# A change to a kernel

A Trainium2 kernel in Tile for eight cores. Each change is traced through the code before it is run; then its result is given, and at the end why.

## The inputs

From the reference program:

~~~python
kernel_name = 'mk_sandwich_d1_jaxref_r8_26acef'
~~~

The reference program's inputs, by name, type and shape, before any split over the cores:

~~~text
L0_attn_x: bfloat16 [4, 1024, 128]
L0_attn_Wq: bfloat16 [128, 128]
L0_attn_bq: bfloat16 [128]
L0_attn_Wk: bfloat16 [128, 128]
L0_attn_bk: bfloat16 [128]
L0_attn_Wv: bfloat16 [128, 128]
L0_attn_bv: bfloat16 [128]
L0_attn_Wo: bfloat16 [128, 128]
L0_attn_bo: bfloat16 [128]
L0_attn_rel_key: bfloat16 [256, 8]
L0_ffn_w1_w: bfloat16 [512, 128]
L0_ffn_w1_s: bfloat16 [512]
L0_ffn_w2_w: bfloat16 [512, 128]
L0_ffn_w2_s: bfloat16 [512]
L0_ffn_h1_w: bfloat16 [512, 512]
L0_ffn_h1_s: bfloat16 [512]
L0_ffn_h2_w: bfloat16 [512, 512]
L0_ffn_h2_s: bfloat16 [512]
L0_ffn_w3_w: bfloat16 [128, 512]
L0_ffn_w3_s: bfloat16 [128]
~~~

## The kernel

This version passes the check below. Lines that stand in the diff are not repeated here, as marked.

~~~python
# ... lines 1 to 3 stand in the diff
import concourse.tile as tile
# ... lines 5 to 339 stand in the diff
        ov = out[:, :, :].rearrange("b (k c h a) e -> b c a h k e", k=4, c=2, h=2, a=64)
        for b in range(4):
            for c in range(2):
                eng = nc.sync if c == 0 else nc.scalar
                for h in range(2):
                    eng.dma_start(
# ... lines 346 to 353 stand in the diff
~~~

## The check

Each version is built for the chip and then run in the instruction-level simulator with its race detector on. The run must end, and the outputs must be finite and agree with the reference within bounds. A version can fail by a data race, a semaphore race, a deadlock, NaN or inf, wrong values, a read of memory that it has not written, or a refusal by the build. The simulator fills memory that was never written with NaN and refuses most reads of bytes that still belong to an earlier tile. Tile gives a tile its slot at its first write; tiles of one tag take their slots in the order in which the code first writes them, while other ready work may be reordered; a deadlock over slots is found when the kernel is built.

## Change 1, to the kernel above

~~~diff
--- before.py
+++ after.py
@@ -1,3 +1,4 @@
+import contextlib
 import numpy as np
 import ml_dtypes
 import concourse.bass as bass
@@ -5,335 +6,422 @@
 from concourse import mybir
 from concourse.kernels.custom_comms.mesh import tile_mesh_allgather_device
 FP32 = mybir.dt.float32
+I32 = mybir.dt.int32
 BF16 = mybir.dt.bfloat16
 ACT = mybir.ActivationFunctionType
 ALU = mybir.AluOpType
 SCALE = 8 ** -0.5
 EPS = 1e-5
 TW = 440
+NEG = -1e30
+MAGIC = 0x5F3759DF
+C_ID = 0
+C_EDGE = 128
+C_HM = C_EDGE + 16
+C_DM = C_HM + 8
+C_CM = C_DM + 16
+C_I2 = C_CM + 192
+C_PM = C_I2 + 64
+C_RR = C_PM + 2
+C_W = C_RR + 1024
 def input_shard_spec():
     return {"L0_attn_x": (("core_a", "core_b"), None, None)}
 def _consts():
     p = np.arange(128)
-    ident = (p[:, None] == p[None, :])
-    causal = (p[:, None] <= p[None, :])
-    im = (7 - (p % 64) // 8)[:, None] == np.arange(8)[None, :]
+    q, d = p // 64, p % 8
+    ident = p[:, None] == p[None, :]
+    c = np.arange(128)[None, :]
+    rr = np.concatenate([(q[:, None] == c // 64) & (7 - i == (c % 64) // 8) & (c % 8 == d[:, None]) for i in range(8)], axis=1)
+    e, pp, i2 = p // 64, (p // 8) % 8, p % 8
+    cc = np.arange(8)[None, :]
+    lo = (e[:, None] == 0) & (pp[:, None] == np.maximum(cc - 8 + i2[:, None], 0))
+    hi = (e[:, None] == 1) & (pp[:, None] == cc + i2[:, None])
     hm = ((p // 8) % 8)[:, None] == np.arange(8)[None, :]
-    dm = (p % 8)[:, None] == np.arange(8)[None, :]
-    return np.concatenate([ident, causal, im, hm, dm], axis=1).astype(ml_dtypes.bfloat16)
+    dm = d[:, None] == (np.arange(16) % 8)[None, :]
+    a = p % 64
+    cm = np.where(np.arange(192)[None, :] - 64 > a[:, None], NEG, 0.0)
+    i2m = a[:, None] == np.arange(64)[None, :]
+    pm = ((p // 8) % 2)[:, None] == np.arange(2)[None, :]
+    parts = [ident, lo, hi, hm, dm, cm, i2m, pm, rr]
+    return np.concatenate([np.asarray(t, np.float32) for t in parts], axis=1).astype(ml_dtypes.bfloat16)
 def kernel(tc, ins, outs):
     nc = tc.nc
     x = ins["L0_attn_x"]
+    rel = ins["L0_attn_rel_key"]
     out = outs[0]
     cst = nc.inline_tensor(_consts(), name="cst")
-    pid = nc.partition_id()
-    r = pid % 2
-    import contextlib
     with contextlib.ExitStack() as st:
         cp = st.enter_context(tc.tile_pool(name="cp", bufs=1))
         wk = st.enter_context(tc.tile_pool(name="wk", bufs=4))
         lgp = st.enter_context(tc.tile_pool(name="lgp", bufs=3, space=bass.MemoryType.PSUM))
+        msp = st.enter_context(tc.tile_pool(name="msp", bufs=1, space=bass.MemoryType.PSUM))
         avp = st.enter_context(tc.tile_pool(name="avp", bufs=1, space=bass.MemoryType.PSUM))
-        msp = st.enter_context(tc.tile_pool(name="msp", bufs=1, space=bass.MemoryType.PSUM))
-        drp = st.enter_context(tc.tile_pool(name="drp", bufs=1, space=bass.MemoryType.DRAM))
         def ct(shape, dt, name):
             return cp.tile(shape, dt, name=name)
+        def lg_tile(name):
+            return lgp.tile([128, 2, 512], FP32, name=name, tag="lg")
+        msb = msp.tile([128, 2, 256], FP32, name="msb")
+        avb = avp.tile([128, 2, 8, 17], FP32, name="avb")
+        ms_next = [0]
+        def ms_tile(shape, dt, name):
+            half = msb[:, ms_next[0], :]
+            ms_next[0] = 1 - ms_next[0]
+            if dt == BF16:
+                half = half.bitcast(BF16)
+            n = int(np.prod(shape[1:]))
+            v = half[0:shape[0], 0:n]
+            return v.rearrange("p (a b) -> p a b", a=shape[1]) if len(shape) == 3 else v
         xt = ct([128, 8, 128], BF16, "xt")
         xv = x[0].rearrange("(n p) e -> p n e", p=128)
-        nc.sync.dma_start(out=xt[:, 0:4, :], in_=xv[:, 0:4, :])
-        zraw = ct([8, 256], BF16, "zraw")
-        rel = ins["L0_attn_rel_key"]
-        nc.scalar.dma_start(out=zraw[:], in_=rel[:, :].rearrange("p d -> d p"), allow_slow_non_contiguous=True)
-        C = ct([128, 280], BF16, "C")
-        nc.sync.dma_start(out=C[:], in_=cst[:, :])
-        W = {}
-        for nm in ("Wk", "Wq", "Wv"):
-            W[nm] = ct([128, 128], BF16, nm)
-            nc.sync.dma_start(out=W[nm][:], in_=ins["L0_attn_" + nm][:, :])
+        C = ct([128, C_RR], BF16, "C")
+        W = {nm: ct([128, 128], BF16, nm) for nm in ("Wk", "Wq", "Wv", "Wo")}
+        def ldw(eng, nm):
+            eng.dma_start(out=W[nm][:], in_=ins["L0_attn_" + nm][:, :])
+        T = ct([128, TW], BF16, "T")
+        nc.gpsimd.memset(T[:], 0.0)
+        nc.sync.dma_start(out=xt[:, 0:2, :], in_=xv[:, 0:2, :])
+        nc.scalar.dma_start(out=C[:], in_=cst[:, 0:C_RR])
+        ldw(nc.sync, "Wq")
+        ldw(nc.scalar, "Wk")
+        RR = ct([128, 8, 128], BF16, "RR")
+        nc.scalar.dma_start(out=RR[:].rearrange("p i c -> p (i c)"), in_=cst[:, C_RR:C_W])
+        cols = ct([128, 8], BF16, "cols")
+        def col(i, src, eng):
+            eng.dma_start(out=cols[:, i:i + 1], in_=src)
+            return cols[:, i:i + 1]
+        def vec(nm):
+            return ins[nm][:].rearrange("(p o) -> p o", o=1)
+        bqc = col(0, vec("L0_attn_bq"), nc.gpsimd)
+        bkc = col(1, vec("L0_attn_bk"), nc.gpsimd)
+        r0c = col(2, bass.AP(tensor=rel, offset=0, ap=[[0, 16], [1, 8], [1, 1]]), nc.gpsimd)
+        A = ct([128, 2, 2, 64], BF16, "A")
+        nc.sync.dma_start(out=xt[:, 2:4, :], in_=xv[:, 2:4, :])
+        nc.sync.dma_start(out=A[:, 0], in_=bass.AP(tensor=rel, offset=0, ap=[[8, 128], [0, 2], [1, 64]]))
+        nc.sync.dma_start(out=A[0:120, 1], in_=bass.AP(tensor=rel, offset=1024, ap=[[8, 120], [0, 2], [1, 64]]))
+        Eg = ct([128, 8], BF16, "Eg")
+        nc.gpsimd.dma_start(out=Eg[0:64, :], in_=bass.AP(tensor=rel, offset=0, ap=[[8, 8], [0, 8], [1, 8]]))
+        nc.gpsimd.dma_start(out=Eg[64:128, :], in_=bass.AP(tensor=rel, offset=1984, ap=[[8, 8], [0, 8], [1, 8]]))
+        ldw(nc.scalar, "Wv")
         nc.sync.dma_start(out=xt[:, 4:8, :], in_=xv[:, 4:8, :])
-        ident = C[:, 0:128]
-        imask = C[:, 256:264]
-        hmask = C[:, 264:272]
-        dmask = C[:, 272:280]
-        cm = ct([128, 64], BF16, "cm")
-        nc.scalar.dma_start(out=cm[:], in_=cst[:, bass.ds(r * 64 + 128, 64)])
-        def col(name, src):
-            t = ct([128, 1], BF16, name)
-            nc.gpsimd.dma_start(out=t[:], in_=src)
-            return t
-        bkc = col("bkc", ins["L0_attn_bk"][:].rearrange("(p o) -> p o", o=1))
-        bqc = col("bqc", ins["L0_attn_bq"][:].rearrange("(p o) -> p o", o=1))
-        r0c = ct([128, 1], BF16, "r0c")
-        nc.gpsimd.dma_start(out=r0c[:], in_=bass.AP(tensor=rel, offset=0, ap=[[0, 16], [1, 8], [1, 1]]))
-        bqB = ct([128, 128], BF16, "bqB")
-        nc.gpsimd.dma_start(out=bqB[:], in_=bass.AP(tensor=ins["L0_attn_bq"], offset=0, ap=[[0, 128], [1, 128]]))
-        bvc = col("bvc", ins["L0_attn_bv"][:].rearrange("(p o) -> p o", o=1))
-        bob = ct([128, 128], BF16, "bob")
-        nc.gpsimd.dma_start(out=bob[:], in_=bass.AP(tensor=ins["L0_attn_bo"], offset=0, ap=[[0, 128], [1, 128]]))
-        Wo = ct([128, 128], BF16, "Wo")
-        nc.sync.dma_start(out=Wo[:], in_=ins["L0_attn_Wo"][:, :])
-        WoP = ct([64, 2, 128], BF16, "WoP")
-        wov = ins["L0_attn_Wo"][:, :].rearrange("(c q d) e -> q c d e", c=8, q=2, d=8)
-        for q in range(2):
-            nc.sync.dma_start(out=WoP[:, q, :], in_=wov[q].rearrange("c d e -> (c d) e")) if False else [
-                nc.sync.dma_start(
-                    out=WoP[:, q, :],
-                    in_=bass.AP(tensor=ins["L0_attn_Wo"], offset=q * 8 * 128, ap=[[16 * 128, 8], [128, 8], [1, 128]]),
-                )
-            ]
+        ldw(nc.sync, "Wo")
+        pid = nc.partition_id()
+        r = pid % 2
+        ident = C[:, C_ID:C_ID + 128]
+        hmask = C[:, C_HM:C_HM + 8]
+        dmask = C[:, C_DM:C_DM + 16]
+        bvc = col(3, vec("L0_attn_bv"), nc.gpsimd)
+        s3c = col(4, vec("L0_ffn_w3_s"), nc.gpsimd)
+        bor = ct([1, 2, 128], BF16, "bor")
+        nc.gpsimd.dma_start(out=bor[:, 0, :], in_=ins["L0_attn_bo"][:].rearrange("(o e) -> o e", o=1))
         xo = ct([128, 4, 128], BF16, "xo")
         xov = x[0].rearrange("(k c h a) e -> c h a k e", k=4, c=2, h=2, a=64)
         for c in range(2):
-            nc.scalar.dma_start(out=xo[64 * c:64 * c + 64, :, :], in_=xov[c, bass.ds(r, 1)].rearrange("h a k e -> (h a) k e"))
-        w1n = ct([128, 4, 128], BF16, "w1n")
-        w2n = ct([128, 4, 128], BF16, "w2n")
-        h1n = ct([128, 4, 512], BF16, "h1n")
-        h2n = ct([128, 4, 512], BF16, "h2n")
+            nc.gpsimd.dma_start(out=xo[64 * c:64 * c + 64, :, :], in_=xov[c, bass.ds(r, 1)].rearrange("h a k e -> (h a) k e"))
+        wn = {}
+        sc = {}
+        for nm, wd in (("w1", 128), ("w2", 128), ("h1", 512), ("h2", 512)):
+            wn[nm] = ct([128, 4, wd], BF16, nm + "n")
+            nc.sync.dma_start(out=wn[nm][:], in_=ins["L0_ffn_" + nm + "_w"][:, :].rearrange("(p a) i -> p a i", a=4))
+            sc[nm] = ct([128, 4], BF16, nm + "s")
+            nc.gpsimd.dma_start(out=sc[nm][:], in_=ins["L0_ffn_" + nm + "_s"][:].rearrange("(p a) -> p a", a=4))
         w3n = ct([128, 512], BF16, "w3n")
-        for t, nm in ((w1n, "w1_w"), (w2n, "w2_w"), (h1n, "h1_w"), (h2n, "h2_w")):
-            nc.sync.dma_start(out=t[:], in_=ins["L0_ffn_" + nm][:, :].rearrange("(a p) i -> p a i", p=128))
         nc.sync.dma_start(out=w3n[:], in_=ins["L0_ffn_w3_w"][:, :])
-        scb = ct([128, 4, 4], BF16, "scb")
-        for i, nm in enumerate(("w1_s", "w2_s", "h1_s", "h2_s")):
-            nc.gpsimd.dma_start(
-                out=scb[:, i, :],
-                in_=ins["L0_ffn_" + nm][:].rearrange("(a p) -> p a", p=128),
-                allow_slow_non_contiguous=True,
-            )
-        s3c = col("s3c", ins["L0_ffn_w3_s"][:].rearrange("(p o) -> p o", o=1))
-        zpad = ct([8, 512], BF16, "zpad")
-        nc.gpsimd.memset(zpad[:], 0.0)
-        nc.vector.tensor_scalar(zpad[:, 129:385], zraw[:], zraw[:, 0:1], None, op0=ALU.subtract)
-        zd = drp.tile([8, 512], BF16, name="zd")
-        nc.scalar.dma_start(out=zd[:, :], in_=zpad[:])
-        T = ct([128, TW], BF16, "T")
-        for q in range(2):
-            src = src_dyn(nc, zd, r, q)
-            nc.sync.dma_start(out=T[64 * q:64 * q + 64, :], in_=src)
-        Vx = ct([128, 8, 16, 9], BF16, "Vx")
-        nc.gpsimd.memset(Vx[:], 1.0)
-        WqR = ct([128, 8, 128], BF16, "WqR")
-        for q in range(2):
-            nc.gpsimd.tensor_copy(
-                WqR[:, :, 64 * q:64 * q + 64].rearrange("p l (i d) -> p l i d", d=8),
-                W["Wq"][:, 64 * q:64 * q + 64].rearrange("p (l d) -> p l d", d=8).unsqueeze(2).to_broadcast([128, 8, 8, 8]),
-            )
+        Vx = ct([128, 8, 8, 17], BF16, "Vx")
+        hm5 = ct([128, 8, 64], BF16, "hm5")
+        nc.gpsimd.tensor_copy(hm5[:], hmask.unsqueeze(2).to_broadcast([128, 8, 64]))
+        nc.gpsimd.memset(Vx[:, :, :, 16:17], 1.0)
+        ones1 = ct([1, 128], BF16, "ones1")
+        nc.gpsimd.memset(ones1[:], 1.0)
         kb = ct([128, 1], FP32, "kb")
-        nc.vector.tensor_tensor(kb[:], bkc[:], r0c[:], ALU.add)
         bqf = ct([128, 1], FP32, "bqf")
-        nc.vector.tensor_copy(bqf[:], bqc[:])
-        bq_sel = ct([128, 8], FP32, "bq_sel")
-        bqt = ct([128, 8, 8], FP32, "bqt")
-        for q in range(2):
-            ps = slice(64 * q, 64 * q + 64)
-            nc.vector.tensor_tensor(
-                bqt[ps], bqB[ps, 64 * q:64 * q + 64].rearrange("p (l d) -> p l d", d=8),
-                dmask[ps].unsqueeze(1).to_broadcast([64, 8, 8]), ALU.mult,
-            )
-        nc.vector.tensor_reduce(bq_sel[:], bqt[:], axis=mybir.AxisListType.X, op=ALU.add)
-        stt = ct([128, 8, 6], FP32, "stt")
-        mv = ct([128, 8, 2], FP32, "mv")
-        lnv = ct([128, 8], FP32, "lnv")
-        rstd = ct([128, 8], FP32, "rstd")
-        xn = ct([128, 8, 128], BF16, "xn")
+        cmA = ct([128, 128], BF16, "cmA")
+        def rsqrt(v, w, name):
+            ve = wk.tile([128, w], FP32, name=name + "ve", tag="nve%d" % w)
+            hv = wk.tile([128, w], FP32, name=name + "hv", tag="nhv%d" % w)
+            y = wk.tile([128, w], FP32, name=name + "y", tag="ny%d" % w)
+            t = wk.tile([128, w], FP32, name=name + "t", tag="nt%d" % w)
+            V = nc.vector
+            V.tensor_scalar(ve[:], v, EPS, None, op0=ALU.add)
+            V.tensor_scalar(hv[:], ve[:], -0.5, None, op0=ALU.mult)
+            V.tensor_scalar(t[:].bitcast(I32), ve[:].bitcast(I32), 1, None, op0=ALU.logical_shift_right)
+            V.tensor_scalar(y[:].bitcast(I32), t[:].bitcast(I32), -1, MAGIC, op0=ALU.mult, op1=ALU.add)
+            for _ in range(2):
+                if w == 1:
+                    V.scalar_tensor_tensor(t[:], y[:], hv[:, 0:1], y[:], op0=ALU.mult, op1=ALU.mult)
+                else:
+                    V.tensor_tensor(t[:], y[:], y[:], ALU.mult)
+                    V.tensor_tensor(t[:], t[:], hv[:], ALU.mult)
+                V.scalar_tensor_tensor(y[:], t[:], 1.5, y[:], op0=ALU.add, op1=ALU.mult)
+            return y
         xnT = ct([128, 1024], BF16, "xnT")
-        xqT = ct([128, 512], BF16, "xqT")
         KT = ct([128, 1024], BF16, "KT")
-        qs = ct([128, 512], BF16, "qs")
+        qs = ct([128, 8, 64], BF16, "qs")
         Qb = ct([128, 8, 8, 64], BF16, "Qb")
         Qr = ct([128, 8, 8, 8, 8], BF16, "Qr")
-        epsb = ct([128, 1], FP32, "epsb")
-        nc.gpsimd.memset(epsb[:], EPS)
-        def rsqrt(o, v, tmp):
-            nc.scalar.activation(tmp, v, ACT.Ln, bias=epsb[:])
-            nc.scalar.activation(o, tmp, ACT.Exp, scale=-0.5)
-        for hf in range(2):
-            n0 = 4 * hf
-            for n in range(n0, n0 + 4):
-                nc.vector.bn_stats(stt[:, n, :], xt[:, n, :])
-                nc.vector.bn_aggr(mv[:, n, :], stt[:, n, :])
-            rsqrt(rstd[:, n0:n0 + 4], mv[:, n0:n0 + 4, 1], lnv[:, n0:n0 + 4])
-            tp = msp.tile([128, 4, 128], BF16, name="tp", tag="ms")
-            for n in range(n0, n0 + 4):
-                nc.vector.tensor_scalar(xn[:, n, :], xt[:, n, :], mv[:, n, 0:1], rstd[:, n:n + 1], op0=ALU.subtract, op1=ALU.mult)
-                nc.tensor.transpose(tp[:, n - n0, :], xn[:, n, :], ident)
-            cs = slice(512 * hf, 512 * hf + 512)
-            qsl = slice(256 * hf, 256 * hf + 256)
+        EL = ct([128, 16, 8], BF16, "EL")
+        def startup(G):
+            n0 = 2 * G
+            s6 = wk.tile([128, 2, 6], FP32, name="s6g", tag="s6g")
+            mv = wk.tile([128, 2, 2], FP32, name="mvg", tag="mvg")
+            for j in range(2):
+                nc.vector.bn_stats(s6[:, j, :], xt[:, n0 + j, :])
+                nc.vector.bn_aggr(mv[:, j, :], s6[:, j, :])
+            rs = rsqrt(mv[:, :, 1], 2, "g%d" % G)
+            xn = wk.tile([128, 2, 128], BF16, name="xn", tag="xn")
+            tp = ms_tile([128, 2, 128], BF16, "tp")
+            for j in range(2):
+                nc.vector.tensor_scalar(xn[:, j, :], xt[:, n0 + j, :], mv[:, j, 0:1], rs[:, j:j + 1], op0=ALU.subtract, op1=ALU.mult)
+                nc.tensor.transpose(tp[:, j, :], xn[:, j, :], ident)
+            cs = slice(256 * G, 256 * G + 256)
             nc.vector.tensor_copy(xnT[:, cs], tp[:].rearrange("p n t -> p (n t)"))
-            nc.vector.tensor_copy(
-                xqT[:, qsl].rearrange("p (m a) -> p m a", a=64),
-                xnT[:, cs].rearrange("p (m t) -> p m t", t=128)[:, :, bass.ds(r * 64, 64)],
+            pp = lg_tile("pp")
+            nc.tensor.matmul(pp[:, 0, 0:256], lhsT=W["Wq"][:], rhs=xnT[:, cs], start=True, stop=True)
+            nc.tensor.matmul(pp[:, 0, 256:512], lhsT=W["Wk"][:], rhs=xnT[:, cs], start=True, stop=True)
+            nc.vector.tensor_scalar(
+                qs[:, n0:n0 + 2, :],
+                pp[:, 0, 0:256].rearrange("p (m t) -> p m t", t=128)[:, :, bass.ds(r * 64, 64)],
+                bqf[:, 0:1], None, op0=ALU.add,
             )
-            kp = lgp.tile([128, 1024], FP32, name="kp", tag="lg")
-            nc.tensor.matmul(kp[:, 0:512], lhsT=W["Wk"][:], rhs=xnT[:, cs], start=True, stop=True)
-            nc.scalar.activation(KT[:, cs], kp[:, 0:512], ACT.Identity, bias=kb[:])
-            nc.tensor.matmul(kp[:, 512:768], lhsT=W["Wq"][:], rhs=xqT[:, qsl], start=True, stop=True)
-            nc.scalar.activation(qs[:, qsl], kp[:, 512:768], ACT.Identity, bias=bqf[:])
-            for hl in range(8):
-                nc.vector.tensor_scalar(
-                    Qb[:, n0:n0 + 4, hl, :], qs[:, qsl].rearrange("p (m a) -> p m a", a=64), hmask[:, hl:hl + 1], None, op0=ALU.mult
+            for j in range(2):
+                nc.tensor.matmul(
+                    pp[:, 1, 128 * j:128 * j + 128], lhsT=xnT[:, 128 * (n0 + j):128 * (n0 + j) + 128], rhs=W["Wv"][:], start=True, stop=True
                 )
-            for h2 in range(2):
-                qp = lgp.tile([128, 4, 256], FP32, name="qp", tag="lg")
-                for h4 in range(4):
-                    hl = 4 * h2 + h4
-                    nc.tensor.matmul(qp[:, h4, :], lhsT=WqR[:, hl, :], rhs=xqT[:, qsl], start=True, stop=True)
-                for h4 in range(4):
-                    hl = 4 * h2 + h4
-                    nc.vector.scalar_tensor_tensor(
-                        Qr[:, n0:n0 + 4, :, hl, :].rearrange("p m g i -> p (m g) i"),
-                        qp[:, h4, :].rearrange("p (g i) -> p g i", i=8),
-                        bq_sel[:, hl:hl + 1],
-                        imask.unsqueeze(1).to_broadcast([128, 32, 8]),
-                        op0=ALU.add, op1=ALU.mult,
+            vsrc = pp[:, 1, 0:256].rearrange("p (n c d) -> p n c d", n=2, d=16)
+            if G < 2:
+                nc.scalar.activation(KT[:, cs], pp[:, 0, 256:512], ACT.Identity, bias=kb[:])
+                nc.scalar.activation(Vx[:, n0:n0 + 2, :, 0:16], vsrc, ACT.Copy)
+            else:
+                nc.vector.tensor_scalar(KT[:, cs], pp[:, 0, 256:512], kb[:, 0:1], None, op0=ALU.add)
+                nc.vector.tensor_copy(Vx[:, n0:n0 + 2, :, 0:16], vsrc)
+            qp = lg_tile("qp")
+            for j in range(2):
+                m = n0 + j
+                nc.vector.tensor_tensor(Qb[:, m], qs[:, m, :].unsqueeze(1).to_broadcast([128, 8, 64]), hm5[:], ALU.mult)
+                for i1 in range(8):
+                    nc.tensor.matmul(
+                        qp[:, j, :].rearrange("p (g l i) -> p g l i", g=8, l=8)[:, :, :, i1],
+                        lhsT=RR[:, i1, :],
+                        rhs=Qb[:, m].rearrange("p l (g i) -> p g l i", i=8)[:, :, :, i1],
+                        start=True, stop=True,
                     )
-            vp = lgp.tile([128, 4, 128], FP32, name="vp", tag="lg")
-            for n in range(n0, n0 + 4):
-                nc.tensor.matmul(vp[:, n - n0, :], lhsT=xnT[:, 128 * n:128 * n + 128], rhs=W["Wv"][:], start=True, stop=True)
-            nc.scalar.activation(
-                Vx[:, n0:n0 + 4, :, 0:8], vp[:].rearrange("p n (h d) -> p n h d", d=8), ACT.Identity
+                dst = Qr[:, m].rearrange("p g l i -> p (g l i)")
+                if G < 2 and j == 1:
+                    nc.scalar.activation(dst, qp[:, j, :], ACT.Copy)
+                else:
+                    nc.vector.tensor_copy(dst, qp[:, j, :])
+        def rel_table():
+            nc.vector.tensor_tensor(
+                EL[:], Eg[:].unsqueeze(1).to_broadcast([128, 16, 8]), dmask.unsqueeze(2).to_broadcast([128, 16, 8]), ALU.mult
             )
-        bvr = ct([128, 128], BF16, "bvr")
-        nc.gpsimd.tensor_copy(bvr[:], bvc[:].to_broadcast([128, 128]))
-        boB = ct([128, 128], FP32, "boB")
-        bp = msp.tile([128, 128], FP32, name="bp", tag="ms")
-        nc.tensor.matmul(bp[:], lhsT=bvr[:], rhs=Wo[:], start=True, stop=True)
-        nc.vector.tensor_tensor(boB[:], bp[:], bob[:], ALU.add)
+            tps = lg_tile("tps")[:, 0, 0:264]
+            el = EL[:].rearrange("p i d -> p (i d)")
+            nc.tensor.matmul(tps[:, 0:8], lhsT=el, rhs=C[:, C_EDGE:C_EDGE + 8], start=True, stop=True)
+            nc.tensor.matmul(tps[:, 256:264], lhsT=el, rhs=C[:, C_EDGE + 8:C_EDGE + 16], start=True, stop=True)
+            nc.tensor.matmul(
+                tps[:, 8:136], lhsT=A[:, 0].rearrange("p q f -> p (q f)"), rhs=ident, start=True, stop=True
+            )
+            nc.tensor.matmul(
+                tps[:, 136:256], lhsT=A[0:120, 1].rearrange("p q f -> p (q f)"), rhs=ident[0:120, 0:120], start=True, stop=True
+            )
+            nc.vector.tensor_scalar(T[:, bass.ds(56 + r * 64, 264)], tps, r0c, None, op0=ALU.subtract)
+        rec = ct([128, 8, 8], FP32, "rec")
+        oT = ct([128, 2, 4, 128], BF16, "oT")
+        u = ct([128, 4, 128], FP32, "u")
+        mr = ct([128, 4], FP32, "mr")
+        xn2T = ct([128, 512], BF16, "xn2T")
+        WoM = ct([128, 2, 128], BF16, "WoM")
+        def pair(m, n, av):
+            dm = m - n
+            lg = lg_tile("lg")
+            for q in range(2):
+                ps = slice(64 * q, 64 * q + 64)
+                nc.tensor.matmul(
+                    lg[:, q, :], lhsT=KT[ps, 128 * n:128 * n + 128],
+                    rhs=Qb[ps, m, :, :].rearrange("p l a -> p (l a)"),
+                    start=True, stop=dm > 2, skip_group_check=True,
+                )
+            if dm == 0:
+                for q in range(2):
+                    ps = slice(64 * q, 64 * q + 64)
+                    nc.tensor.matmul(
+                        lg[:, q, :].rearrange("p (l a) -> p l a", a=64), lhsT=cmA[ps, :],
+                        rhs=C[ps, C_I2:C_I2 + 64].unsqueeze(1).to_broadcast([64, 8, 64]),
+                        start=False, stop=False, skip_group_check=True,
+                    )
+            if dm <= 2:
+                for g in range(8):
+                    t0 = -128 * dm - 8 * g + 312
+                    for q in range(2):
+                        ps = slice(64 * q, 64 * q + 64)
+                        nc.tensor.matmul(
+                            lg[:, q, :].rearrange("p (l a) -> p l a", a=64)[:, :, 8 * g:8 * g + 8],
+                            lhsT=T[ps, t0:t0 + 128],
+                            rhs=Qr[ps, m, g, :, :].rearrange("p l i -> p (l i)"),
+                            start=False, stop=g == 7, skip_group_check=True,
+                        )
+            P = wk.tile([128, 16, 64], BF16, name="P", tag="P")
+            nc.scalar.activation(P[:].rearrange("p h a -> p (h a)"), lg[:].rearrange("p q c -> p (q c)"), ACT.Exp, scale=SCALE)
+            for c in range(8):
+                nc.tensor.matmul(
+                    av[:, c, :], lhsT=P[:, 2 * c:2 * c + 2, :].rearrange("p h a -> p (h a)"),
+                    rhs=Vx[:, n, c, :],
+                    start=(n == 0 and c == 0), stop=(n == m), skip_group_check=True,
+                )
+        def attend(m):
+            av = avb[:, m % 2]
+            for n in range(m + 1):
+                pair(m, n, av)
+            oS = wk.tile([128, 8, 16], BF16, name="oS", tag="oS")
+            nc.vector.reciprocal(rec[:, m, :], av[:, :, 16])
+            nc.vector.tensor_tensor(oS[:], av[:, :, 0:16], rec[:, m, :].unsqueeze(2).to_broadcast([128, 8, 16]), ALU.mult)
+            otp = ms_tile([128, 128], BF16, "otp")
+            nc.tensor.transpose(otp[:], oS[:].rearrange("p c d -> p (c d)"), ident)
+            k, mm = m // 2, m % 2
+            nc.vector.tensor_copy(oT[:, :, k, 64 * mm:64 * mm + 64], otp[:].rearrange("p (q a) -> p q a", a=64))
+        def block_tail(k):
+            ao = ms_tile([128, 128], FP32, "ao")
+            for i in range(2):
+                nc.tensor.matmul(ao[:], lhsT=oT[:, i, k, :], rhs=WoM[:, i, :], start=i == 0, stop=False)
+            for i in range(2):
+                nc.tensor.matmul(ao[:], lhsT=ones1[:], rhs=bor[:, i, :], start=False, stop=i == 1)
+            s6 = wk.tile([128, 6], FP32, name="s6", tag="s6")
+            m2 = wk.tile([128, 2], FP32, name="m2", tag="m2")
+            nc.vector.bn_stats(s6[:], ao[:])
+            nc.vector.bn_aggr(m2[:], s6[:])
+            rs = rsqrt(m2[:, 1:2], 1, "o%d" % k)
+            nc.vector.scalar_tensor_tensor(u[:, k, :], ao[:], rs[:, 0:1], xo[:, k, :], op0=ALU.mult, op1=ALU.add)
+            nc.vector.tensor_tensor(mr[:, k:k + 1], m2[:, 0:1], rs[:], ALU.mult)
+            s6b = wk.tile([128, 6], FP32, name="s6b", tag="s6")
+            m2b = wk.tile([128, 2], FP32, name="m2b", tag="m2")
+            nc.vector.bn_stats(s6b[:], u[:, k, :])
+            nc.vector.bn_aggr(m2b[:], s6b[:])
+            rsb = rsqrt(m2b[:, 1:2], 1, "p%d" % k)
+            xn2 = wk.tile([128, 128], BF16, name="xn2", tag="xn2")
+            nc.vector.tensor_scalar(xn2[:], u[:, k, :], m2b[:, 0:1], rsb[:, 0:1], op0=ALU.subtract, op1=ALU.mult)
+            xtp = ms_tile([128, 128], BF16, "xtp")
+            nc.tensor.transpose(xtp[:], xn2[:], ident)
+            nc.vector.tensor_copy(xn2T[:, 128 * k:128 * k + 128], xtp[:])
         scf = ct([128, 4, 4], FP32, "scf")
-        nc.gpsimd.tensor_copy(scf[:], scb[:])
-        s1h = ct([128, 4], FP32, "s1h")
-        nc.vector.tensor_scalar(s1h[:], scf[:, 0, :], 0.5, None, op0=ALU.mult)
-        s12 = ct([128, 4], FP32, "s12")
-        nc.vector.tensor_tensor(s12[:], s1h[:], scf[:, 1, :], ALU.mult)
-        nc.gpsimd.tensor_scalar(w3n[:], w3n[:], s3c[:, 0:1], None, op0=ALU.mult)
-        w1T = ct([128, 512], BF16, "w1T")
-        w2T = ct([128, 512], BF16, "w2T")
-        h1T = ct([128, 4, 512], BF16, "h1T")
-        h2T = ct([128, 4, 512], BF16, "h2T")
+        s3f = ct([128, 1], FP32, "s3f")
+        wT = {
+            "w1": ct([128, 512], BF16, "w1T"), "w2": ct([128, 512], BF16, "w2T"),
+            "h1": ct([128, 4, 512], BF16, "h1T"), "h2": ct([128, 4, 512], BF16, "h2T"),
+        }
         w3T = ct([128, 4, 128], BF16, "w3T")
+        def scale_weights():
+            for i, nm in enumerate(("w1", "w2", "h1", "h2")):
+                if nm == "w2":
+                    nc.gpsimd.tensor_scalar(scf[:, i, :], sc[nm][:], 0.5, None, op0=ALU.mult)
+                else:
+                    nc.gpsimd.tensor_copy(scf[:, i, :], sc[nm][:])
+                for a in range(4):
+                    nc.gpsimd.tensor_scalar(wn[nm][:, a, :], wn[nm][:, a, :], scf[:, i, a:a + 1], None, op0=ALU.mult)
+            nc.gpsimd.tensor_copy(s3f[:], s3c)
+            nc.gpsimd.tensor_scalar(w3n[:], w3n[:], s3f[:, 0:1], None, op0=ALU.mult)
         def wtrans(dst, srcs):
-            tp = msp.tile([128, 4, 128], BF16, name="wtp", tag="ms")
+            tp = ms_tile([128, 4, 128], BF16, "wtp")
             for i, s in enumerate(srcs):
                 nc.tensor.transpose(tp[:, i, :], s, ident)
             nc.vector.tensor_copy(dst, tp[:].rearrange("p a b -> p (a b)"))
-        jobs = []
-        jobs.append((w1T[:], [w1n[:, a, :] for a in range(4)]))
-        jobs.append((w2T[:], [w2n[:, a, :] for a in range(4)]))
-        for kbk in range(4):
-            jobs.append((h1T[:, kbk, :], [h1n[:, a, 128 * kbk:128 * kbk + 128] for a in range(4)]))
-        for kbk in range(4):
-            jobs.append((h2T[:, kbk, :], [h2n[:, a, 128 * kbk:128 * kbk + 128] for a in range(4)]))
-        jobs.append((w3T[:].rearrange("p a b -> p (a b)"), [w3n[:, 128 * a:128 * a + 128] for a in range(4)]))
-        rec = ct([128, 8, 8], FP32, "rec")
-        oT = ct([64, 4, 2, 128], BF16, "oT")
-        x1 = ct([128, 4, 128], FP32, "x1")
-        xn2T = ct([128, 512], BF16, "xn2T")
-        for m in range(8):
-            av = avp.tile([128, 8, 18], FP32, name="av", tag="av")
-            for n in range(m + 1):
-                dm = m - n
-                lg = lgp.tile([128, 2, 512], FP32, name="lg", tag="lg")
-                for q in range(2):
-                    ps = slice(64 * q, 64 * q + 64)
-                    nc.tensor.matmul(
-                        lg[:, q, :], lhsT=KT[ps, 128 * n:128 * n + 128],
-                        rhs=Qb[ps, m, :, :].rearrange("p l a -> p (l a)"),
-                        start=True, stop=dm > 2, skip_group_check=True,
-                    )
-                if dm <= 2:
-                    for g in range(8):
-                        t0 = -128 * dm - 8 * g + 312
-                        for q in range(2):
-                            ps = slice(64 * q, 64 * q + 64)
-                            nc.tensor.matmul(
-                                lg[:, q, :].rearrange("p (l a) -> p l a", a=64)[:, :, 8 * g:8 * g + 8],
-                                lhsT=T[ps, t0:t0 + 128],
-                                rhs=Qr[ps, m, g, :, :].rearrange("p l i -> p (l i)"),
-                                start=False, stop=g == 7, skip_group_check=True,
-                            )
-                P = wk.tile([128, 16, 64], BF16, name="P", tag="P")
-                nc.scalar.activation(P[:].rearrange("p h a -> p (h a)"), lg[:].rearrange("p q c -> p (q c)"), ACT.Exp, scale=SCALE)
-                if dm == 0:
-                    nc.vector.tensor_tensor(P[:], P[:], cm[:].unsqueeze(1).to_broadcast([128, 16, 64]), ALU.mult)
-                for c in range(8):
-                    nc.tensor.matmul(
-                        av[:, c, :], lhsT=P[:, 2 * c:2 * c + 2, :].rearrange("p h a -> p (h a)"),
-                        rhs=Vx[:, n, 2 * c:2 * c + 2, :].rearrange("p h d -> p (h d)"),
-                        start=(n == 0 and c == 0), stop=(n == m), skip_group_check=True,
-                    )
-            oS = wk.tile([128, 8, 8], BF16, name="oS", tag="oS")
-            for q in range(2):
-                ps = slice(64 * q, 64 * q + 64)
-                nc.vector.reciprocal(rec[ps, m, :], av[ps, :, 9 * q + 8])
-                nc.vector.tensor_tensor(
-                    oS[ps, :, :], av[ps, :, 9 * q:9 * q + 8], rec[ps, m, :].unsqueeze(2).to_broadcast([64, 8, 8]), ALU.mult
-                )
-            otp = msp.tile([64, 128], BF16, name="otp", tag="ms")
-            nc.tensor.transpose(otp[:], oS[:].rearrange("p c d -> p (c d)"), ident)
-            k, mm = m // 2, m % 2
-            nc.vector.tensor_copy(oT[:, k, :, 64 * mm:64 * mm + 64], otp[:].rearrange("p (q a) -> p q a", a=64))
-            for _ in range(2):
-                if jobs:
-                    wtrans(*jobs.pop(0))
-            if mm == 1:
-                ao = msp.tile([128, 128], FP32, name="ao", tag="ms")
-                for q in range(2):
-                    nc.tensor.matmul(ao[:], lhsT=oT[:, k, q, :], rhs=WoP[:, q, :], start=q == 0, stop=q == 1)
-                t = wk.tile([128, 128], FP32, name="t", tag="t")
-                nc.vector.tensor_tensor(t[:], ao[:], boB[:], ALU.add)
-                s6 = wk.tile([128, 6], FP32, name="s6", tag="s6")
-                m2 = wk.tile([128, 2], FP32, name="m2", tag="m2")
-                rs = wk.tile([128, 2], FP32, name="rs", tag="rs")
-                nc.vector.bn_stats(s6[:], t[:])
-                nc.vector.bn_aggr(m2[:], s6[:])
-                rsqrt(rs[:, 0:1], m2[:, 1:2], rs[:, 1:2])
-                nc.vector.tensor_scalar(t[:], t[:], m2[:, 0:1], rs[:, 0:1], op0=ALU.subtract, op1=ALU.mult)
-                nc.vector.tensor_tensor(x1[:, k, :], t[:], xo[:, k, :], ALU.add)
-                s6b = wk.tile([128, 6], FP32, name="s6b", tag="s6")
-                m2b = wk.tile([128, 2], FP32, name="m2b", tag="m2")
-                rsb = wk.tile([128, 2], FP32, name="rsb", tag="rs")
-                nc.vector.bn_stats(s6b[:], x1[:, k, :])
-                nc.vector.bn_aggr(m2b[:], s6b[:])
-                rsqrt(rsb[:, 0:1], m2b[:, 1:2], rsb[:, 1:2])
-                xn2 = wk.tile([128, 128], BF16, name="xn2", tag="xn2")
-                nc.vector.tensor_scalar(xn2[:], x1[:, k, :], m2b[:, 0:1], rsb[:, 0:1], op0=ALU.subtract, op1=ALU.mult)
-                xtp = msp.tile([128, 128], BF16, name="xtp", tag="ms")
-                nc.tensor.transpose(xtp[:], xn2[:], ident)
-                nc.vector.tensor_copy(xn2T[:, 128 * k:128 * k + 128], xtp[:])
-        while jobs:
-            wtrans(*jobs.pop(0))
+        jobs = [(wT[nm][:], [wn[nm][:, a, :] for a in range(4)]) for nm in ("w1", "w2")]
+        for nm in ("h1", "h2"):
+            for b in range(4):
+                jobs.append((wT[nm][:, b, :], [wn[nm][:, a, b::4] for a in range(4)]))
+        jobs.append((w3T[:].rearrange("p a b -> p (a b)"), [w3n[:, b::4] for b in range(4)]))
         hA = ct([128, 4, 512], BF16, "hA")
         hB = ct([128, 4, 512], BF16, "hB")
         hC = ct([128, 4, 512], BF16, "hC")
-        for ob in range(4):
-            ab = lgp.tile([128, 2, 512], FP32, name="ab", tag="lg")
-            nc.tensor.matmul(ab[:, 0, :], lhsT=w1T[:, 128 * ob:128 * ob + 128], rhs=xn2T[:], start=True, stop=True)
-            nc.tensor.matmul(ab[:, 1, :], lhsT=w2T[:, 128 * ob:128 * ob + 128], rhs=xn2T[:], start=True, stop=True)
-            th = wk.tile([128, 512], FP32, name="th", tag="th")
-            nc.scalar.activation(th[:], ab[:, 0, :], ACT.Tanh, scale=s1h[:, ob:ob + 1])
-            nc.vector.scalar_tensor_tensor(th[:], th[:], 1.0, ab[:, 0, :], op0=ALU.add, op1=ALU.mult)
-            nc.vector.scalar_tensor_tensor(hA[:, ob, :], ab[:, 1, :], s12[:, ob:ob + 1], th[:], op0=ALU.mult, op1=ALU.mult)
-        for (wT, src, dst, si) in ((h1T, hA, hB, 2), (h2T, hB, hC, 3)):
-            for ob in range(4):
-                hp = lgp.tile([128, 512], FP32, name="hp", tag="lg")
-                for kbk in range(4):
-                    nc.tensor.matmul(hp[:], lhsT=wT[:, kbk, 128 * ob:128 * ob + 128], rhs=src[:, kbk, :], start=kbk == 0, stop=kbk == 3)
-                nc.scalar.activation(dst[:, ob, :], hp[:], ACT.Gelu, scale=scf[:, si, ob:ob + 1])
         mine = ct([128, 4, 128], BF16, "mine")
+        def silu(t0, t1):
+            w = t1 - t0
+            nb = 512 // w
+            for o0 in range(0, 4, nb):
+                obs = range(o0, min(4, o0 + nb))
+                ab = lg_tile("ab")
+                for i, nm in enumerate(("w1", "w2")):
+                    for j, ob in enumerate(obs):
+                        nc.tensor.matmul(
+                            ab[:, i, j * w:j * w + w], lhsT=wT[nm][:, 128 * ob:128 * ob + 128], rhs=xn2T[:, t0:t1], start=True, stop=True
+                        )
+                cw = w * len(obs)
+                th = wk.tile([128, 512], FP32, name="th", tag="th")
+                nc.scalar.activation(th[:, 0:cw], ab[:, 0, 0:cw], ACT.Tanh, scale=0.5)
+                nc.vector.scalar_tensor_tensor(th[:, 0:cw], th[:, 0:cw], 1.0, ab[:, 0, 0:cw], op0=ALU.add, op1=ALU.mult)
+                nc.vector.tensor_tensor(
+                    hA[:, o0:o0 + len(obs), t0:t1],
+                    th[:, 0:cw].rearrange("p (o t) -> p o t", t=w), ab[:, 1, 0:cw].rearrange("p (o t) -> p o t", t=w), ALU.mult,
+                )
+        def hidden(nm, src, dst, t0, t1):
+            w = t1 - t0
+            for o0 in range(0, 4, 2):
+                hp = lg_tile("hp")
+                for j in range(2):
+                    ob = o0 + j
+                    for b in range(4):
+                        nc.tensor.matmul(
+                            hp[:, j, 0:w], lhsT=wT[nm][:, b, 128 * ob:128 * ob + 128], rhs=src[:, b, t0:t1], start=b == 0, stop=b == 3
+                        )
+                nc.scalar.activation(dst[:, o0:o0 + 2, t0:t1], hp[:, :, 0:w], ACT.Gelu)
+        def final(k0, k1):
+            nk = k1 - k0
+            fp = ms_tile([128, 2, 128], FP32, "fp")
+            s6 = wk.tile([128, 2, 6], FP32, name="s6c", tag="s6g")
+            m2 = wk.tile([128, 2, 2], FP32, name="m2c", tag="mvg")
+            for j in range(nk):
+                k = k0 + j
+                for b in range(4):
+                    nc.tensor.matmul(fp[:, j, :], lhsT=hC[:, b, 128 * k:128 * k + 128], rhs=w3T[:, b, :], start=b == 0, stop=b == 3)
+                nc.vector.bn_stats(s6[:, j, :], fp[:, j, :])
+                nc.vector.bn_aggr(m2[:, j, :], s6[:, j, :])
+            rs = rsqrt(m2[:, 0:nk, 1], nk, "f%d" % k0)
+            mm = wk.tile([128, 2], FP32, name="mm", tag="mm")
+            nc.vector.tensor_tensor(mm[:, 0:nk], m2[:, 0:nk, 0], rs[:, 0:nk], ALU.mult)
+            nc.vector.tensor_tensor(mm[:, 0:nk], mm[:, 0:nk], mr[:, k0:k1], ALU.add)
+            for j in range(nk):
+                k = k0 + j
+                t = wk.tile([128, 128], FP32, name="tf", tag="tf")
+                nc.vector.scalar_tensor_tensor(t[:], fp[:, j, :], rs[:, j:j + 1], u[:, k, :], op0=ALU.mult, op1=ALU.add)
+                nc.vector.tensor_scalar(mine[:, k, :], t[:], mm[:, j:j + 1], None, op0=ALU.subtract)
+        nc.gpsimd.tensor_copy(bqf[:], bqc)
+        nc.gpsimd.tensor_tensor(kb[:], bkc, r0c, ALU.add)
+        startup(0)
+        rel_table()
+        nc.vector.tensor_copy(cmA[:], C[:, bass.ds(C_CM + 64 - r * 64, 128)])
+        startup(1)
+        attend(0)
+        attend(1)
+        for i in range(2):
+            nc.gpsimd.tensor_scalar(WoM[:, i, :], W["Wo"][:], C[:, C_PM + i:C_PM + i + 1], None, op0=ALU.mult)
+        bw = ms_tile([1, 128], FP32, "bw")
+        nc.tensor.matmul(bw[:], lhsT=bvc, rhs=W["Wo"][:], start=True, stop=True)
+        nc.vector.tensor_copy(bor[:, 1, :], bw[:])
+        scale_weights()
+        startup(2)
+        block_tail(0)
+        attend(2)
+        attend(3)
+        startup(3)
+        block_tail(1)
+        for m in (4, 5):
+            attend(m)
+            for _ in range(3):
+                wtrans(*jobs.pop(0))
+        silu(0, 256)
+        block_tail(2)
+        attend(6)
+        while jobs:
+            wtrans(*jobs.pop(0))
+        silu(256, 384)
+        attend(7)
+        hidden("h1", hA, hB, 0, 384)
+        block_tail(3)
+        silu(384, 512)
+        hidden("h2", hB, hC, 0, 384)
+        hidden("h1", hA, hB, 384, 512)
+        final(0, 2)
+        hidden("h2", hB, hC, 384, 512)
+        final(2, 4)
         every = ct([128, 8, 512], BF16, "every")
-        for k in range(4):
-            fp = msp.tile([128, 128], FP32, name="fp", tag="ms")
-            for kbk in range(4):
-                nc.tensor.matmul(fp[:], lhsT=hC[:, kbk, 128 * k:128 * k + 128], rhs=w3T[:, kbk, :], start=kbk == 0, stop=kbk == 3)
-            s6 = wk.tile([128, 6], FP32, name="s6c", tag="s6")
-            m2 = wk.tile([128, 2], FP32, name="m2c", tag="m2")
-            rs = wk.tile([128, 2], FP32, name="rsc", tag="rs")
-            nc.vector.bn_stats(s6[:], fp[:])
-            nc.vector.bn_aggr(m2[:], s6[:])
-            rsqrt(rs[:, 0:1], m2[:, 1:2], rs[:, 1:2])
-            t = wk.tile([128, 128], FP32, name="tf", tag="t")
-            nc.vector.tensor_scalar(t[:], fp[:], m2[:, 0:1], rs[:, 0:1], op0=ALU.subtract, op1=ALU.mult)
-            nc.vector.tensor_tensor(mine[:, k, :], t[:], x1[:, k, :], ALU.add)
         tile_mesh_allgather_device(
             tc, every[:], mine[:].rearrange("p k e -> p (k e)"), "R p f -> S p R f", replica_groups=[list(range(8))]
         )
@@ -346,8 +434,3 @@
                         out=ov[b, c, :, h],
                         in_=every[64 * c:64 * c + 64, 2 * b + h, :].rearrange("p (k e) -> p k e", e=128),
                     )
-def src_dyn(nc, zd, r, q):
-    base = zd[:, :]
-    win = base[:, bass.ds(65 - r * 64, TW)]
-    ap = [list(d) for d in win.ap]
-    return bass.AP(tensor=win.tensor, offset=win.offset, ap=[[1, 8], ap[0], ap[1]])
~~~

### Trace

1. Hunks in order.
 - The constants become a 1450-column table with `C_*` offsets. The DRAM round trip `zd`/`src_dyn`, `WqR`, `WoP`, `bqB` and `cm` go.
 - PSUM becomes `lgp` (3 slots of two banks), one tile `msb` used in halves by `ms_tile`, and one tile `avb`.
 - `rsqrt` moves to VectorE integer arithmetic.
 - `startup(G)` builds K, V, Qb and Qr for two token tiles. `rel_table` builds `T` by matmul.
 - The mask becomes a matmul. `Vx` becomes 17 wide. The output projection uses `oT` and `WoM`.
 - FFN weights load as `(p a)` and are pre-scaled. The tail is split into `silu`, `hidden` and `final`.
 - `src_dyn` at the end is removed together with its only caller.

2. Offsets. The parts are 128, 8+8, 8, 16, 192, 64, 2 and 8*128 wide. The constants give 128, 144, 152, 168, 360, 424, 426 and 1450, so every slice lands on its part. `C` loads columns 0 to 426 and `RR` loads the rest.

3. PSUM space. `lg_tile` is [128,2,512] FP32, two banks, times 3 is 6. `msb` is 2*256*4 = 2048 bytes, one bank. `avb` is 2*8*17*4 = 1088 bytes, padded to one bank. The total is exactly 8. SBUF holds roughly 110 KiB, far from the limit.

4. Do accumulation groups in the shared banks clear each other? The Trainium skill's PSUM page says `first_mm` clears the bits of the whole bank over the written quadrants, leaving the data. In `avb`, `start=(n == 0 and c == 0)` at m=1 clears bits that m=0 no longer needs, since its last matmul stands earlier in the code. For c=1 to 7 at n=0 the bits are clear, so they overwrite; for n=1 and later they add. Tile keeps two TensorE instructions on one bank in queue order, and TensorE matmuls complete in order. The same holds for `ao`: four consecutive matmuls with no other `msb` write between them. `fp` runs j=0 to its stop before j=1 starts. No group is broken.

5. Is a half of `msb` reused too soon? The halves are views of one permanent tile, so each reuse is an ordinary write-after-read on the same bytes, and cross-engine accesses to one bank are serialized. `wtp` in BF16 takes 512 elements, 1024 bytes, exactly one half; `fp` takes 256 FP32 elements, also one half.

6. Slots of `lg`. `startup` writes `pp`, then `qp`; `pp` is read out without needing anything after a third slot. `pair`, `silu` and `hidden` each use one slot at a time. No tile's last read depends on a later slot, so no cycle forms. The `wk` tags have four slots and short lives.

7. `rsqrt`. The shift is logical on raw bits. `t * -1 + MAGIC` on int32 runs in the fp32 ALU, so values near 5e8 and 1.6e9 are rounded by some tens of units in the bit pattern. That is a relative error near 1e-5 in the seed. Two Newton steps with `hv = -0.5*ve` and `(t + 1.5)*y` follow, leaving about 5e-6. This is finite and close enough.

8. `T`. The old table was `T[(q,i',d), t] = z[j]-z[0]` with j = t+i'-64-64r. The new write at `56 + r * 64` gives j = s+i'-8.
 - s=0: `lo` picks row max(i'-8,0) = 0, which minus `r0c` is zero.
 - s=8+p: `A[:, 0]` row p, flat p*8+f, is row p+i'. This matches.
 - s=136+p: offset 1024 is row 128, p up to 119, last flat index 2039 < 2048.
 - s=256+cc: `hi` over rows 248 to 255.

 For j > 255 within the new write the new value is -r0 where the old was 0. Since j = 255 - (query - key), that is a future key, and it only enters dm=0, which is masked. Every column `t0:t0+128` up to 440 is covered by the memset. The difference is harmless.

9. Mask. `cmA[a, j]` comes from column 64-64r+j, giving NEG when j-64r > a. The matmul with the 64-wide identity adds this for all eight heads. Each q uses its own bank and row half. Exp of -1e30*SCALE is 0, and each query keeps at least its own key, so column 16 is positive.

10. Qr. RR for `i1` maps partition (q,l,d) to (q,7-i1,d), summing over l. Qb is masked by `hm5`, so only head l survives. The output view `[:, :, :, i1]` runs over g and then l. The rhs rearrangement of `"p l (g i)"` must run over g and then l too, since both sizes are 8 and no shape check would catch a swap. Read as `p g l i`, the two agree, and Qr[m,g,l,i] equals the old product with `imask`. The eight strided writes accumulate nothing, so their starts are harmless.

11. Output projection. `Vx[:, n, c]` holds both heads of pair c plus ones. Rows of `av` are (h2,a), and the transpose puts e=16c+d on partitions. `WoM` keeps (p//8)%2 == i, so the wrong half of each pair is dropped. `bor` row 1 is written from `bw` before `block_tail(0)`.

12. FFN order. Output o = 4p+a sits at partition p, chunk a. The next layer contracts columns `b::4`, and w3 likewise. Scales use the same layout; the 0.5 sits on w2 and `tanh(0.5x)+1` completes SiLU. The first six jobs (w1, w2, all of h1) precede `silu(0, 256)`, and the rest precede the hidden layers. `u - mr` is x1, and `final` subtracts m*rs + mr.

13. Order of startup and attention. `attend(2)` and `attend(3)` need tiles 0 to 3, written by `startup(0)` and `startup(1)`. `attend(4)` follows `startup(2)`, and `attend(6)` follows `startup(3)`. `kb` and `bqf` are written ahead of `startup(0)`. VectorE instructions take at most one PSUM tensor, and GpSimd touches only SBUF.

14. Weighing. No ordering, slot or space fault is established. The riskiest new access is the strided Qr matmul, closed by equal (g, l) order on both sides; next is the shared `avb` bank, closed by TensorE queue order. A wrong value there would be the likeliest failure. The forecast is a pass.

Verdict before the run: it passes the check (chance of passing: 66 in 100).

### Result

The version passed the check.

## Why change 1 passed

A near version read memory that it had not written, or went out of bounds:

~~~text
concourse.bass_interp.WorkerFailure: Worker process crashed during simulation: 1 (exit code 1), 2 (exit code 1), 3 (exit code 1), 4 (exit code 1), 5 (exit code 1), 6 (exit code 1), 7 (exit code 1), 8 (exit code 1)
Worker 1 raised RuntimeError: Attempt to read data for sbuf tensor kb_177 (id: 31) accessed memory that's uninitialized
(The other workers' errors are in this exception's `raised`, and on stderr.)
~~~

From that version to this one:

~~~diff
--- before.py
+++ after.py
@@ -383,7 +383,7 @@
                 nc.vector.scalar_tensor_tensor(t[:], fp[:, j, :], rs[:, j:j + 1], u[:, k, :], op0=ALU.mult, op1=ALU.add)
                 nc.vector.tensor_scalar(mine[:, k, :], t[:], mm[:, j:j + 1], None, op0=ALU.subtract)
-        nc.vector.tensor_copy(bqf[:], bqc)
+        nc.gpsimd.tensor_copy(bqf[:], bqc)
+        nc.gpsimd.tensor_tensor(kb[:], bkc, r0c, ALU.add)
         startup(0)
-        nc.vector.tensor_tensor(kb[:], bkc, r0c, ALU.add)
         rel_table()
         nc.vector.tensor_copy(cmA[:], C[:, bass.ds(C_CM + 64 - r * 64, 128)])
~~~

The place that could most easily have broken is the bias `kb`. `startup(0)` reads it in `nc.scalar.activation(KT[:, cs], pp[:, 0, 256:512], ACT.Identity, bias=kb[:])`, since G is 0 and below 2. In the passing version `nc.gpsimd.tensor_tensor(kb[:], bkc, r0c, ALU.add)` stands before `startup(0)`, so Tile sees the write first and makes the read depend on it.

In the near version the same sum, on `nc.vector`, stood after `startup(0)`. Tile builds its dependencies from the order in which the code issues accesses, so that order made the read precede the write and the write wait for it. All eight workers crashed, and the one message printed, worker 1's, names `kb_177` as uninitialized. It does not name the reader; by the code it is that activation, because it is the only read of `kb` before the late write. The deciding rule comes from the code order and the language's dependency tracking; the message confirms the effect.

`bqf` was already ahead of `startup(0)` in both versions; only its engine moved. That the engine move alone matters is not run, and nothing printed suggests it does: the writer's position decides. `cmA` and `T` are also written before their first readers in `attend(0)`.

The trace in hindsight. Step 13 decided it: "`kb` and `bqf` are written ahead of `startup(0)`", though in one clause and without quoting the reader. Step 14 ranked the strided Qr matmul and `avb` above it, while the near failure was at `kb`.

The recounts hold: 1450 columns, 6+1+1 banks, 1088 bytes, last flat index 2039, table end 440, six jobs before `silu(0, 256)`.

The result settles in the simulator the step 7 rounding, the step 10 index order and the step 4 group order; none is settled for a chip. No step rested on left-out lines.

To carry over. When setup writes are moved among helper calls in a Tile kernel, find for each small constant tile, bias columns included, its first reader inside the called function, and check that the write is issued before that call.
